# A change to a kernel

A Trainium2 kernel in raw Bass. Each change is traced through the code before it is run; then its result is given, and at the end why.

## The inputs

From the reference program:

~~~python
kernel_name = 'mk_gnn_resnorm_d2_gnn_r8_460da1'
~~~

The reference program's inputs, by name, type and shape:

~~~text
x: float32 [12500, 64]
src: int32 [400000]
dst: int32 [400000]
edge_attr_3: float32 [400000, 3]
L0_gnn_g: float32 [64, 192]
L0_gnn_mu: float32 [3, 3]
L0_gnn_sigma: float32 [3, 3]
L0_gnn_root_w: float32 [64, 64]
L0_gnn_bias: float32 [64]
L1_gnn_W_self1: float32 [64, 64]
L1_gnn_W_neigh1: float32 [64, 64]
L1_gnn_b1: float32 [64]
L1_gnn_W_self2: float32 [64, 64]
L1_gnn_W_neigh2: float32 [64, 64]
L1_gnn_b2: float32 [64]
~~~

## The kernel

This version passes the check below. Parts that the changes do not touch are left out, as marked.

~~~python
from contextlib import ExitStack
import concourse.bass as bass
from concourse import mybir
F32 = mybir.dt.float32
I32 = mybir.dt.int32
F16 = mybir.dt.float16
BF16 = mybir.dt.bfloat16
ALU = mybir.AluOpType
ACT = mybir.ActivationFunctionType
AX_X = mybir.AxisListType.X
P = 128
D = 64
K = 3
# ... lines 14 to 16 left out
NT = 98
KB = 32
W = 4
JW = P // W
NU = JW // 2
RU = 4
U = 4
CB = KB // U
HB = NT // 2
HP = NT + 1
GW = NT * W
CW = HP * W
NW = NT * JW
AW = K * D + 1
TW = 3 * D
PK = 4096
DT = 2
T4 = 16
# ... lines 35 to 40 stand in the diff
TW_ = T_X + 2 * JW + 2
LW = JW // 2
BIG = float(1 << 23)
PIECES = 14
PARTS = ((0, 26), (26, 24), (50, 24), (74, 24))
def gnn_kernel(nc, x, src, dst, attr, g, mu, sigma, root_w, bias, w_self1, w_neigh1, b1,
# ... lines 47 to 49 left out
    NB = NT * KB
    GE = KB * P
# ... lines 52 to 62 left out
    with ExitStack() as ctx:
        def sb(name, shape, dt=F32):
            return ctx.enter_context(nc.sbuf_tensor(name, shape, dt))
        def sem(name):
            return ctx.enter_context(nc.semaphore(name))
        rA = sb("rA", [P, NT * AW])
# ... lines 69 to 88 stand in the diff
        sq_nat = rA[0:NT, A * GE:(A + 1) * GE]
        wst = rA[:, 0:K * NB].rearrange("p (k b) -> p k b", k=K)
        w_nat = rB[0:NT, 0:K * GE].rearrange("p (k e) -> p k e", k=K)
# ... lines 92 to 95 left out
        src_st = rE[:, 0:NB].bitcast(I32)
        src_nat = rE[0:NT, o_src:o_src + GE]
        hi_st = rE[:, o_src:o_src + NB].bitcast(I32)
        dst_nat = rE[0:NT, o_dst:o_dst + GE]
        hit_t = rE[0:NT, o_dst:o_dst + KB * NT].rearrange("p (k t) -> p k t", t=NT)
        hit_j = rE[0:NT, o_dst + KB * NT:o_dst + KB * NT + KB * JW].rearrange("p (k j) -> p k j", j=JW)
        sel = rE[0:NT, o_dst:o_dst + JW * JW].rearrange("p (e j) -> p e j", j=JW)
        sel2 = rE[0:NT, o_dst + JW * JW:o_dst + 2 * JW * JW].rearrange("p (e j) -> p e j", j=JW)
        o = o_dst + KB * (NT + JW)
        tabf, rank = rE[:, o:o + TW_], rE[:, o + TW_:o + TW_ + JW]
        o += TW_ + JW
        hist = rE[:, o:o + 2 * JW].rearrange("p (c j) -> p c j", c=2)
        tb = rE[:, o + 2 * JW:o + 8 * JW].rearrange("p (k j) -> p k j", j=JW)
        o += 8 * JW
# ... lines 110 to 116 stand in the diff
        ring = rA[:, 0:2 * NT * P // 2].bitcast(BF16).rearrange("p (s h n) -> p s h n", s=2, n=P)
        x_all = rE[:, 600:600 + NT * D].rearrange("p (t d) -> p t d", d=D)
        o = 600 + NT * D
        cat0 = rE[:, o:o + 2048].rearrange("p (s t c) -> p s t c", s=2, t=4)
# ... lines 121 to 127 stand in the diff
        catT = gcol[:, 256:256 + 2 * P].rearrange("p (s c) -> p s c", s=2)
        tot = gcol[:, 512:512 + 2 * D].rearrange("p (s d) -> p s d", s=2)
# ... lines 130 to 138 left out
        cols = sb("cols", [P, 2, 4, KB])
# ... lines 140 to 148 left out
        iota = sb("iota", [P, P])
# ... lines 150 to 154 left out
        tile128 = sb("tile128", [P, NT])
# ... lines 156 to 162 left out
        zero = sb("zero", [P, 2 * P], BF16)
        local = sb("local", [P, CB])
# ... lines 165 to 174 left out
        sca = sb("sca", [P, 2, KB])
        scb = sb("scb", [P, 2, KB])
# ... lines 177 to 179 left out
        wi = sb("wi", [P, 2, KB], I32)
        wf = sb("wf", [P, 2, KB])
        cf = sb("cf", [P, 2, U])
        ci = sb("ci", [P, 2, U], I32)
        both, behind2, merged_i, parts_i, parts = sca, bmx, winw, wi, wf
        win_p = bmn
        pw = [ctx.enter_context(nc.psum_tensor(f"pw{i}", [P, 2, 512], F32)) for i in range(4)]
        pb = [pw[i // 2][:, i % 2, :] for i in range(8)]
        pu = [pw[0], pw[1], pw[3]]
        sums = pb[4]
        s_load = {k: sem(f"s_load_{k}") for k in ("src", "dst", "attr")}
        s_pad = sem("s_pad")
        s_const = sem("s_const")
        s_pre = sem("s_pre")
        s_wt = sem("s_wt")
# ... lines 195 to 215 left out
        s_tick = [sem(f"s_tick{k}") for k in range(5)]
        a_idx = [sem(f"a_idx{s}") for s in range(2)]
# ... lines 218 to 226 stand in the diff
        a_list = sem("a_list")
        a_hand = sem("a_hand")
# ... lines 229 to 231 left out
        a_evac = sem("a_evac")
# ... lines 233 to 237 left out
        x_add = sem("x_add")
        f_dig = sem("f_dig")
        f_st = [sem(f"f_st{k}") for k in range(len(PARTS))]
        f_step = sem("f_step")
# ... lines 242 to 258 left out
        dn = [{k: sem(f"d{n}_{k}") for k in ("sum", "cat", "tr", "ca", "mm", "post", "sd", "out0", "out1", "T")}
# ... lines 260 to 267 left out
        def evacuate(eng, n, done):
# ... lines 269 to 272 left out
            (eng.copy if eng is nc.scalar else eng.tensor_copy)(o, i).then_inc(done, 1)
# ... lines 274 to 282 left out
        NORM = ((11, 0, 28), (18, 28, 56), (25, 56, 84), (27, 84, NT))
# ... lines 284 to 288 left out
        def _(sp):
# ... lines 290 to 353 left out
            for part, (base, n) in enumerate(PARTS):
                end = part == len(PARTS) - 1
# ... lines 356 to 373 left out
            for part, (base, n) in enumerate(PARTS):
                sp.reg_mov(sent[part], 1)
                with sp.Fori(0, tiles[n], 1) as c:
# ... lines 377 to 380 left out
                    sp.sem_inc(s_tick[4], 1)
# ... lines 382 to 390 left out
            for part in range(len(PARTS)):
                sp.wait_ge(f_st[part], sp.snap(sent[part], min_val=1, max_val=1 << 24))
                sp.sem_inc(s_tick[4], 1)
# ... lines 394 to 412 left out
        def _(pool):
            pool.iota(iota[:], [[1, P]], base=0, channel_multiplier=0, allow_small_or_imprecise_dtypes=True).then_inc(s_const, 1)
            pool.wait_ge(s_const, 1)
            pool.iota(pidx[:], [[1, 1]], base=0, channel_multiplier=1, allow_small_or_imprecise_dtypes=True).then_inc(s_const, 1)
            pool.wait_ge(s_const, 2)
            pool.iota(iperm[:], [[1, NT], [NT, W]], base=0, channel_multiplier=0, allow_small_or_imprecise_dtypes=True).then_inc(s_const, 1)
            pool.wait_ge(s_const, 3)
            pool.iota(tile128[:], [[P, NT]], base=0, channel_multiplier=0, allow_small_or_imprecise_dtypes=True).then_inc(s_const, 1)
            pool.wait_ge(s_const, 4)
            pool.iota(tile_g[:], [[-GW * JW, NT]], base=0, channel_multiplier=0, allow_small_or_imprecise_dtypes=True).then_inc(s_const, 1)
            pool.wait_ge(s_const, 5)
# ... lines 424 to 435 stand in the diff
                                out=gath[:, s, u * CB + b, :], out_offset=None, in_=x,
                                in_offset=bass.IndirectOffsetOnAxis(ap=idx[:, s, u * CB + b:u * CB + b + 1], axis=0),
                            ).then_inc(a_g[s][u], 16)
        @block.scalar
        def _(act):
# ... lines 441 to 454 left out
            for j in range(K * A):
# ... lines 456 to 459 left out
            act.wait_ge(s_sq, 2 * K * A)
            for k in range(K):
                act.activation(w_nat[:, k, :], w_nat[:, k, :], ACT.Exp).then_inc(s_nat[2 + k], 1)
            for n in range(2 * QUADS, FIELDS * QUADS):
# ... lines 464 to 477 stand in the diff
                for u in range(U):
                    ahead = u < U - 1 or not last
# ... lines 480 to 492 stand in the diff
                        act.copy(stage[:, s, :, j * 2 * W:(j + 1) * 2 * W].rearrange("p h (w n) -> p w h n", w=2),
                                 pu[j % 3][:, :, 0:CW].rearrange("p w (h n) -> p w h n", n=W)).then_inc(a_evac, 1)
                        if ahead:
                            rows(s2, u2, jj)
# ... lines 497 to 502 stand in the diff
                for s in range(2):
# ... lines 504 to 506 left out
            def deviation_of(b, lo, hi):
                act.wait_ge(e_st, b + 1)
                act.activation(stat[:, 2, lo:hi], stat[:, 1, lo:hi], ACT.Sqrt, bias=eps_t[:], scale=1.0 / D).then_inc(e_sd, 1)
            def rows_of(c):
                s, n = c % 2, min(4, NT - 4 * c)
                act.copy(cat0[:, s, 0:n, K * D:2 * P], x_all[:, 4 * c:4 * c + n, :]).then_inc(e_xc, 1)
# ... lines 513 to 516 left out
            for c in range(25):
# ... lines 518 to 521 left out
                for h in range(2):
                    ins = act.copy(catT0[:, s, h, 0:n, :], pb[2 * s + h][:, 0:n * P].rearrange("p (t q) -> p t q", q=P))
                ins.then_inc(e_ca, 1)
# ... lines 525 to 536 left out
            for n in range(2):
# ... lines 538 to 541 left out
                def transposed(t, s):
                    act.wait_ge(m["tr"], t + 3)
                    act.wait_ge(m["mm"], t + 1)
                    act.copy(catT[:, s, :], pb[2 + s][:, 0:P]).then_inc(m["ca"], 1)
# ... lines 546 to 565 left out
        def _(pe):
# ... lines 567 to 590 left out
            for c in range(2):
                pe.wait_ge(s_hit, c + 1)
                for k in range(KB):
                    t = pe.matmul(pb[6 + c][0:NT, 0:JW], hit_t[:, k, :], hit_j[:, k, :], start=(k == 0), stop=(k == KB - 1))
                t.then_inc(s_hist, 1)
            pe.wait_ge(s_pre_t, 1)
            pe.matmul(pb[5][0:NT, 0:2], tri[0:NT, :], top[0:NT, :], start=True, stop=True).then_inc(s_tile, 1)
            pe.wait_ge(s_same, 1)
            pe.matmul(pb[4][0:NT, 256:257], ones_t, same_p[:, 0:1], start=True, stop=True).then_inc(s_same, 1)
# ... lines 600 to 602 left out
            pe.wait_ge(s_evv, done_dve(FIELDS * QUADS - 1))
            pe.wait_ge(s_tabw, 1)
# ... lines 605 to 618 stand in the diff
            def part_of(word, c, size, top):
                v = pe.snap(word, min_val=0, max_val=(1 << 24) - 1)
                return pe.snap(v // size if c else v % size, min_val=1, max_val=top)
            def pairs(bank, many, slot, before):
                ins = pe.matmul(bank[:, 0:1], zero[:, 0:P], zero[:, 0:1], start=True, stop=False, skip_group_check=True)
                if before is not None:
                    ins.then_inc(before, 1)
                with pe.Fori(0, many, 1):
                    q = pe.snap(xr, min_val=1, max_val=1 << 24)
                    r = slot(q)
                    pe.wait_ge(x_rdy, q)
                    for b in range(2):
                        ins = pe.matmul(bank[:, 0:CW], lo1h[:, bass.ds(r, 1), :, b].rearrange("p o c -> p (o c)"),
                                        comp[:, bass.ds(r, 1), b, :].rearrange("p o c -> p (o c)"), start=False, stop=False,
                                        skip_group_check=True)
                    ins.then_inc(x_used, 1)
                    pe.reg_add(xr, xr, 1)
            def rest(many):
                pe.wait_ge(x_add, pe.snap(xk, min_val=1, max_val=1 << 24))
                pairs(pb[5], many, lambda q: q % RU + RU, None)
                pe.reg_add(xk, xk, 1)
            def chunk(t, s, u):
                if u == 0:
                    pe.wait_ge(a_col, 32 * t + 33)
# ... lines 643 to 662 stand in the diff
                elif n >= 3:
                    pe.wait_ge(a_evac, t * NU + n)
            def unit(t, n, pairs_w):
                evacuated(t, n)
                pe.wait_ge(a_pair, t * NU + (n + 1))
                for w in range(2):
                    if pairs_w == 0:
                        r = 2 * n % (2 * RU)
                        ins = pe.matmul(pu[n % 3][:, w, 0:CW], lo_flat[:, r, w, :], comp[:, r, w, :], start=True, stop=True)
                        if n % (NU // U) == 2 and w == 0:
                            ins.then_inc(a_chunk, 1)
                    for p in range(pairs_w):
                        r = ((2 * n + w) * pairs_w + p) % (2 * RU)
                        for b in range(2):
                            ins = pe.matmul(pu[n % 3][:, w, 0:CW], lo1h[:, r, :, b], comp[:, r, b, :],
                                            start=(p == b == 0), stop=(p == pairs_w - 1 and b == 1))
                            if n % (NU // U) == 2 and w == p == b == 0:
                                ins.then_inc(a_chunk, 1)
                ins.then_inc(a_used, 1)
            def next_of(t):
                return pe.snap((t + 1) % 2, min_val=0, max_val=1)
            def first_tile(t):
                s = pe.snap(t % 2, min_val=0, max_val=1)
                pe.wait_ge(a_col, 32 * t + 33)
                pe.sem_inc(s_tick[0], 1)
                for u in range(U):
                    if u % 2 == 0:
                        pe.load(many_w, tab[0:1, bass.ds(s * TW_ + (T_X + u // 2 * LW), LW)])
                    for n in range(u * NU // U, (u + 1) * NU // U):
                        evacuated(t, n)
                        pe.sem_inc(s_tick[0], 1)
# ... lines 694 to 698 left out
                        if n % (NU // U) == 1:
# ... lines 700 to 706 left out
                pe.sem_inc(a_list, 1)
            def tile_counts(t, pairs_w, late=True):
                s = pe.snap(t % 2, min_val=0, max_val=1) if not isinstance(t, int) else t % 2
                for u in range(U):
                    for n in range(u * NU // U, (u + 1) * NU // U):
                        unit(t, n, pairs_w)
                        if late and n == 2 // max(1, pairs_w) - 1:
                            listed(next_of(t) if not isinstance(t, int) else 1 - t % 2)
                        if n % (NU // U) == 1:
                            chunk(t, s, u)
                pe.reg_mov(xw, words[T_X - T_TILES])
                pe.reg_mov(xn, words[T_XT - T_TILES])
            with pe.Fori(0, DT, 1) as i:
                first_tile(i)
            tile_counts(DT, 2, late=False)
            with pe.Fori(0, T4 - DT - 1, 1) as i:
                tile_counts(i + (DT + 1), 2)
            with pe.Fori(0, TM - T4, 1) as i:
                tile_counts(i + T4, 1)
            with pe.Fori(0, NT - 1 - TM, 1) as i:
                tile_counts(i + TM, 0)
            tile_counts(NT - 1, 0)
            listed((NT - 1) % 2)
            pe.wait_ge(s_bound, 1)
            pe.matmul(pb[5][0:1, 0:P], bound[:, 0:1], ident[:], start=True, stop=True).then_inc(s_bound, 1)
            pe.wait_ge(s_cfg, 5)
            planes = pe.value_load(cfg[0:1, 2:3], min_val=1, max_val=3)
            wins = pe.value_load(cfg[0:1, 3:4], min_val=1, max_val=JW)
            tiles = {n: pe.value_load(cfg[0:1, f:f + 1], min_val=1, max_val=n) for n, f in FIX.items()}
            fixed = pe.alloc_register("fixed")
            pe.reg_mov(fixed, 16)
            for part, (base, n) in enumerate(PARTS):
                with pe.Fori(0, tiles[n], 1):
                    pe.wait_ge(f_tab, pe.snap(fixed, min_val=16, max_val=16 * NT + 16))
                    pe.sem_inc(s_tick[0], 1)
# ... lines 742 to 751 left out
            def turned(c):
# ... lines 753 to 757 left out
                for h in range(2):
                    for t in range(n):
                        ins = pe.transpose(pb[2 * s + h][:, t * P:(t + 1) * P], cat0[:, s, t, h * P:(h + 1) * P], ident[:])
                ins.then_inc(e_tr, 1)
            def weighted(c):
# ... lines 763 to 766 left out
                for t in range(n):
                    for h in range(2):
                        ins = pe.matmul(pb[6 + s][:, t * D:(t + 1) * D], catT0[:, s, h, t, :], w0[:, h, :],
                                        start=(h == 0), stop=(h == 1))
                ins.then_inc(e_mm, 1)
# ... lines 772 to 780 left out
            for n in range(2):
# ... lines 782 to 788 left out
                def dense(t, s):
                    pe.wait_ge(m["sum"], t + 1)
                    pe.matmul(pb[s][:, 0:1], zero[:, 0:P], zero[:, 0:1], start=True, stop=False, skip_group_check=True)
                    with pe.Fori(0, planes, 1):
                        v = pe.snap(ready[s], min_val=16, max_val=1 << 24)
                        for h in range(2):
                            pe.wait_ge(d_ld[s][h], v)
                            for k in range(HB):
                                hi = h * HB + k
                                ins = pe.matmul(pb[s][:, 0:TW], ring[:, s, hi, :], table[:, hi].rearrange("p c d -> p (c d)"),
# ... lines 799 to 821 left out
        def _(dve):
# ... lines 823 to 899 left out
            for c in range(2):
                ins = V.tensor_scalar(inner[0:NT, c, :], inner[0:NT, c, :], top[0:NT, c:c + 1], None, ALU.max)
# ... lines 902 to 932 left out
            for c in range(2):
                V.tensor_copy(sca[0:NT, c, :], pb[6 + c][0:NT, 0:JW])
                ins = V.tensor_copy(hist[0:NT, c, :], pb[6 + c][0:NT, 0:JW])
# ... lines 936 to 950 left out
            for c in range(2):
                ins = V.tensor_scalar(upto[:, c, :], upto[:, c, :], pb[5][0:NT, c:c + 1], None, ALU.add)
            link(ins)
            first, pairs, flag, at, code, rest = [tb[0:NT, k, :] for k in range(6)]
# ... lines 955 to 1008 left out
            V.tensor_copy(iota_h[:], iota[:])
            V.tensor_scalar(win_p[:], iota[:, 0:JW], float(GW * P), None, ALU.mult)
            V.memset(comp[:].rearrange("p r b c -> p (r b) c")[:, :, GW:CW], 1.0)
            V.memset(gr[:], -1.0e6)
            V.memset(lr[:], -1.0)
            V.memset(wgath[:, :, :, K * D:AW], 1.0).then_inc(a_ones, 1)
            V.memset(bound[:], 0.0)
            dve.wait_ge(s_outw, 16 * K)
            dve.wait_ge(s_eva, done_act(FIELDS * QUADS - 1))
# ... lines 1018 to 1040 stand in the diff
                                locol[:, bass.ds(b, 2)][:, None, :].broadcast_to([P, P, 2]), ALU.is_equal)
                for h in range(2):
                    out_c = comp[:, r, h, 0:GW] if one else comp[:, bass.ds(r, 1), h, 0:GW].rearrange("p o c -> p (o c)")
                    if isinstance(base, float):
                        ins = V.tensor_scalar(out_c, iperm[:], base, gcol[:, bass.ds(b + h, 1)], ALU.add, ALU.is_equal)
                    else:
                        ins = V.tensor_scalar(out_c, iperm[:], gcol[:, bass.ds(b + h, 1)], base, ALU.subtract, ALU.is_equal)
                return ins
            def ones_at(r, j, at, even):
                V.tensor_tensor(lo1h[:, r], iota_2[:], lr[:, None, bass.ds(even, 2)].broadcast_to([P, P, 2]), ALU.is_equal)
                for h in range(2):
                    ins = V.tensor_scalar(comp[:, r, h, 0:GW], iperm[:], float(GW * j), gr[:, bass.ds(at + h, 1)],
# ... lines 1053 to 1064 left out
            def rest_used():
                dve.wait_ge(x_used, dve.snap(xr, min_val=1, max_val=1 << 24) + (2 * RU - 1))
            words = [dve.alloc_register(f"word{k}") for k in range(T_X + 2)]
# ... lines 1068 to 1072 left out
            def words_of(t, s):
                dve.wait_ge(a_col, t * 32 + 33)
# ... lines 1075 to 1100 stand in the diff
            def at_hand(t, pairs_w):
                dve.wait_ge(a_pair, t * NU)
# ... lines 1103 to 1109 left out
            def merge(t):
                dve.wait_ge(a_col, t * 32 + 33)
                dve.sem_inc(s_tick[3], 1)
# ... lines 1113 to 1118 left out
                V.tensor_scalar(gr[:, 0:AT1], gcol[:, bass.ds(b0, AT1)], tile_base(t), float(P), ALU.add, ALU.mult).then_inc(a_mrg, 1)
# ... lines 1120 to 1122 left out
                for j in range(JW):
# ... lines 1124 to 1126 left out
                    ins = V.tensor_copy(both[:, :, j], gr[:, bass.ds(at, 2)])
                ins.then_inc(a_mrg, 1)
                step(3)
                V.tensor_tensor(both[:], both[:], win_p[:, None, :].broadcast_to([P, 2, JW]), ALU.subtract).then_inc(a_mrg, 1)
                step(4)
                V.tensor_scalar(behind2[:], both[:, 0, :], 0.0, BIG, ALU.is_lt, ALU.mult).then_inc(a_mrg, 1)
# ... lines 1133 to 1140 left out
            def merged_counts(t, last=False):
                s = slot_of(t)
                dve.wait_ge(a_pair, t * NU)
# ... lines 1144 to 1146 left out
                for u in range(U):
                    for n in range(u * NU // U, (u + 1) * NU // U):
                        dve.wait_ge(a_used, t * NU + (n + 1))
                        r = 2 * n % (2 * RU)
                        for w in range(2):
                            j = 2 * n + w
                            V.tensor_scalar(lo_flat[:, r, w, :], iota_h[:], parts[:, 1, j:j + 1], None, ALU.is_equal)
                            ins = V.tensor_scalar(comp[:, r, w, 0:GW], iperm[:], parts[:, 0, j:j + 1], None, ALU.is_equal)
                        ins.then_inc(a_pair, 1)
# ... lines 1156 to 1165 left out
            def base_of(t):
                V.tensor_scalar(wbase[:], win_g[:], tile_base(t), None, ALU.add).then_inc(a_base, 1)
                dve.wait_ge(a_base, t + 1)
                dve.sem_inc(s_tick[3], 1)
# ... lines 1170 to 1172 left out
            def first_tile(t):
# ... lines 1174 to 1186 left out
                dve.wait_ge(a_evac, t * NU + (NU + 2))
                dve.sem_inc(s_tick[3], 1)
                bound_of(t, s)
            def listed(t, s):
                with dve.Fori(0, dve.snap(xn, min_val=1, max_val=JW), 1) as e:
                    v = dve.snap(xw[0], min_val=JW, max_val=(1 << 24) - 1)
                    j = dve.snap(v % JW, min_val=0, max_val=JW - 1)
                    b0, many = dve.snap(xw[1], min_val=0, max_val=NB), dve.snap(v // JW, min_val=1, max_val=NB // 2)
                    dve.wait_ge(a_used, t * NU + (NU + RU))
                    dve.sem_inc(s_tick[3], 1)
                    rest_of(b0, many, wbase[:, bass.ds(j, 1)])
                    dve.load(xw, tab[0:1, bass.ds(s * TW_ + e * 2 + (T_X + 2), 2)])
                    rest_used()
                    dve.wait_ge(a_evac, t * NU + (NU + 2))
                    counts = stage[:, bass.ds(s, 1), :, bass.ds(j * W, W)].rearrange("p o h n -> p (o h) n")
                    V.tensor_tensor(counts, pb[5][:, 0:CW].rearrange("p (h n) -> p h n", n=W), counts, ALU.add).then_inc(x_add, 1)
                    dve.reg_add(xk, xk, 1)
                dve.wait_ge(x_add, dve.snap(xk, min_val=1, max_val=1 << 24))
                bound_of(t, s)
            def tile_counts(t, pairs_w, late=True):
                s = slot_of(t)
                words_of(t, s)
                at_hand(t, pairs_w)
                if not late:
                    base_of(t)
                for u in range(U):
                    for n in range(u * NU // U, (u + 1) * NU // U):
                        dve.wait_ge(a_used, t * NU + (n + 1 + RU - RU // pairs_w))
                        for w in range(2):
# ... lines 1216 to 1221 left out
                            for p in range(pairs_w):
                                ins = ones_at((j * pairs_w + p) % (2 * RU), j, at + 2 * p, even + 2 * p)
                        ins.then_inc(a_pair, 1)
# ... lines 1225 to 1234 left out
            dve.wait_ge(x_used, dve.snap(xr, min_val=1, max_val=1 << 24) + (2 * RU - 1))
            dve.sem_inc(a_pair, DT * NU)
# ... lines 1237 to 1239 left out
            dve.wait_ge(a_used, T4 * NU + RU)
            for _ in range(22):
                dve.sem_inc(s_tick[3], 1)
            with dve.Fori(0, TM - T4, 1) as i:
                tile_counts(i + T4, 1)
            dve.wait_ge(a_pair, TM * NU)
            merge(TM)
            for _ in range(1):
                dve.sem_inc(s_tick[3], 1)
            with dve.Fori(0, NT - 1 - TM, 1) as i:
# ... lines 1250 to 1256 stand in the diff
            V.tensor_copy(bound[:, 0:1], stat[:, 0, 0:1]).then_inc(s_bound, 1)
            dve.wait_ge(s_bound, 2)
            link(V.tensor_reduce(stat[0:1, 0, 0:1], pb[5][0:1, 0:P], AX_X, ALU.max))
            link(V.tensor_scalar(stat[0:1, 0, 0:1], stat[0:1, 0, 0:1], 256.0, None, ALU.is_ge))
            for f, n in [(f, n) for n, f in FIX.items()] + [(2, 3), (3, JW), (4, PIECES)]:
                V.tensor_scalar(cfg[0:1, f:f + 1], stat[0:1, 0, 0:1], float(n - 1), 1.0, ALU.mult, ALU.add).then_inc(s_cfg, 1)
# ... lines 1263 to 1274 left out
            for part, (base, n) in enumerate(PARTS):
                dve.sem_inc(f_st[part], 1)
                dve.reg_mov(sent, 1)
                with dve.Fori(0, tiles[n], 1) as c:
# ... lines 1279 to 1281 left out
                    dve.sem_inc(s_tick[3], 1)
                    dve.wait_ge(f_tab, dve.snap(fixed, min_val=16, max_val=16 * NT + 16))
                    dve.sem_inc(s_tick[3], 1)
                    with dve.Fori(0, wins, 1) as cw:
# ... lines 1286 to 1290 left out
                        V.tensor_tensor(fbase[:], tile_g[:, bass.ds(v, 1)], win_g[:, bass.ds(w, 1)], ALU.add).then_inc(f_step, 1)
                        dve.wait_ge(f_step, q)
                        dve.sem_inc(s_tick[3], 1)
                        rest_of(dve.snap(word % PK, min_val=0, max_val=NB - 2), dve.snap(word // PK, min_val=1, max_val=NB // 2), fbase[:])
                        rest_used()
                        V.tensor_copy(f0, pb[5][:, 0:GW]).then_inc(f_step, 1)
                        dve.wait_ge(f_step, q + 1)
                        V.tensor_tensor(r1, pb[5][:, 0:GW], f0, ALU.subtract).then_inc(f_step, 1)
                        dve.wait_ge(f_step, q + 2)
                        digits = [stage[:, k, 0:NT, bass.ds(w * W, W)] for k in range(2)]
                        left = r1.rearrange("p (h n) -> p h n", n=W)
                        V.tensor_copy(digits[0], left).then_inc(f_step, 1)
                        dve.wait_ge(f_step, q + 3)
                        V.tensor_tensor(digits[1], left, digits[0], ALU.subtract).then_inc(x_add, 1)
                        dve.reg_add(xk, xk, 1)
                        dve.reg_add(step, step, 4)
                        dve.wait_ge(x_add, dve.snap(xk, min_val=1, max_val=1 << 24))
                        dve.sem_inc(s_tick[3], 1)
                    dve.sem_inc(f_dig, 1)
                    dve.reg_add(fixed, fixed, 16)
# ... lines 1311 to 1313 left out
                dve.sem_inc(s_tick[3], 1)
# ... lines 1315 to 1320 left out
            def scale(c, s, n):
                if c >= 2:
                    dve.wait_ge(e_tr, c - 1)
                V.tensor_tensor(cat0[:, s, 0:n, 0:K * D], acc[:, 4 * c:4 * c + n, 0:K * D],
                                rcnt[:, 4 * c:4 * c + n, None].broadcast_to([P, n, K * D]), ALU.mult).then_inc(e_cat, 1)
            def biased(c, s, n):
                dve.wait_ge(e_mm, c + 1)
                V.tensor_tensor(z0[:, s, 0:n, :], pb[6 + s][:, 0:n * D].rearrange("p (t d) -> p t d", d=D),
                                bias_t[:, 0:1, :].broadcast_to([P, n, D]), ALU.add).then_inc(e_z, 1)
            def residual(c, s, n):
                dve.wait_ge(e_y, c + 1)
                V.tensor_tensor(acc[:, 4 * c:4 * c + n, 0:D], y0[:, s, 0:n, :], x_all[:, 4 * c:4 * c + n, :], ALU.add).then_inc(e_res, 1)
            def normed_part(b, part):
                _, lo, hi = NORM[b]
# ... lines 1335 to 1338 left out
                if part == 0:
                    dve.wait_ge(e_res, (hi + 3) // 4)
                    dve.wait_ge(e_cat, (hi + 3) // 4)
# ... lines 1342 to 1345 left out
                elif part == 2:
                    link(V.tensor_tensor(h1, h0, h0, ALU.mult))
                    V.tensor_reduce(stat[:, 1, lo:hi], h1, AX_X, ALU.add).then_inc(e_st, 1)
# ... lines 1349 to 1378 left out
            for n in range(2):
                m = dn[n]
                table = (T1, T2)[n]
                dve.sem_inc(m["sum"], 2)
# ... lines 1383 to 1387 left out
                    V.tensor_reduce(tot[:, s, :], pb[s][:, 0:TW].rearrange("p (c d) -> p d c", c=3), AX_X, ALU.add).then_inc(m["sum"], 1)
# ... lines 1389 to 1398 left out
                def hidden(t, s, i):
                    dve.wait_ge(m["mm"], t + 3)
                    V.tensor_tensor(zt, pb[4 + s][:, 0:D], bias_t[:, 1, :], ALU.add).then_inc(d_st, 1)
# ... lines 1402 to 1405 left out
                    V.scalar_tensor_tensor(rt, zt, 0.0, piece_of(T2, t, 0), ALU.max, ALU.subtract).then_inc(d_st, 1)
# ... lines 1407 to 1409 left out
                    V.tensor_tensor(piece_of(T2, t, 2), rt, piece_of(T2, t, 1), ALU.subtract).then_inc(m["post"], 1)
                def normed(t, s, i):
# ... lines 1412 to 1421 left out
                    dve.sem_inc(s_tick[3], 1)
# ... lines 1423 to 1427 left out
                    V.tensor_scalar(ot[:, s, :], ht, bag[:, 0:1], rs, ALU.subtract, ALU.mult).then_inc(m["post"], 1)
# ... lines 1429 to 1441 left out
        "L1_gnn_W_self1", "L1_gnn_W_neigh1", "L1_gnn_b1", "L1_gnn_W_self2", "L1_gnn_W_neigh2", "L1_gnn_b2"]
def kernel(**inputs):
# ... lines 1444 to 1450 stand in the diff
        arrays[f"in_{name}"] = a
        args.append(nc.dram_tensor(f"in_{name}", a.shape, mybir.dt.from_np(a.dtype), kind="ExternalInput").ap())
# ... lines 1453 to 1457 left out
~~~

## The check

Each version is built for the chip and then run in the instruction-level simulator with its race detector on. The run must end, and the outputs must be finite and agree with the reference within bounds. A version can fail by a data race, a semaphore race, a deadlock, NaN or inf, wrong values, a read of memory that it has not written, or a refusal by the build. The simulator fills memory that was never written with NaN and refuses most reads of bytes that still belong to an earlier tile.

## Change 1, to the kernel above

~~~diff
--- before.py
+++ after.py
@@ -35,6 +35,10 @@
 TM = 48
 AT1, AT2 = 40, 104
 LP = AT2 + 8
+SB = 256
+RE = 13896
+ROWS = (1, 2, 1, 0)
+RB = sum(ROWS)
 T_WIN, T_B0, T_CHUNK, T_TILES, T_XT = 0, 11, 12, 12 + U, 12 + U + U // 2
 PO = 256
 T_X = T_XT + 1
@@ -69,20 +73,20 @@
         rB = sb("rB", [P, 2 * HP * P // 2])
         gcol = sb("gcol", [P, NB + 2])
         locol = sb("locol", [P, NB + 2], BF16)
-        rE = sb("rE", [P, 12872])
+        rE = sb("rE", [P, RE])
         acc = rA[:].rearrange("p (t a) -> p t a", a=AW)
         stage = rB[:].bitcast(BF16).rearrange("p (s h n) -> p s h n", s=2, n=P)
         gath = rE[:, 0:2 * KB * D].rearrange("p (s b d) -> p s b d", s=2, d=D)
         o = 2 * KB * D
         wgath = rE[:, o:o + 2 * CB * AW].rearrange("p (s b a) -> p s b a", s=2, a=AW)
         o += 2 * CB * AW
-        onehot = rE[:, o:o + CB * P].rearrange("p (b n) -> p b n", n=P)
-        o += CB * P
+        onehot = rE[:, o:o + 2 * CB * P].rearrange("p (s b n) -> p s b n", s=2, n=P)
+        o += 2 * CB * P
         comp = rE[:, o:o + RU * 4 * CW // 2].bitcast(F16).rearrange("p (r b c) -> p r b c", r=2 * RU, b=2)
         o_lo = o + RU * 4 * CW // 2
         lo1h = rE[:, o_lo:o_lo + RU * 4 * P // 2].bitcast(F16).rearrange("p (r c b) -> p r c b", r=2 * RU, b=2)
         lo_flat = rE[:, o_lo:o_lo + RU * 4 * P // 2].bitcast(F16).rearrange("p (r w c) -> p r w c", r=2 * RU, w=2)
-        assert o_lo + RU * 4 * P // 2 <= 12872
+        assert o_lo + RU * 4 * P // 2 <= RE
         o_src = 2 * KB * D
         o_dst = o
         attr_nat = rA[0:NT, 0:A * GE].rearrange("p (e a) -> p e a", a=A)
@@ -110,7 +114,7 @@
         wj = rE[:, o:o + 2 * KB].bitcast(I32).rearrange("p (c k) -> p c k", c=2)
         wg = rE[:, o + 2 * KB:o + 4 * KB].rearrange("p (c k) -> p c k", c=2)
         near, rel, place = [rE[:, o + k * JW:o + (k + 1) * JW] for k in range(3)]
-        assert o + 4 * KB <= 12872
+        assert o + 4 * KB <= RE
         dst_col = gcol[:, 0:NB]
         T1 = rB[:, 0:NT * TW // 2].bitcast(BF16).rearrange("p (t c d) -> p t c d", c=3, d=D)
         T2 = rE[:, 0:NT * TW // 2].bitcast(BF16).rearrange("p (t c d) -> p t c d", c=3, d=D)
@@ -121,7 +125,7 @@
         catT0 = rE[:, o + 2048:o + 4096].rearrange("p (s h t c) -> p s h t c", s=2, h=2, t=4)
         z0 = rE[:, o + 4096:o + 4608].rearrange("p (s t d) -> p s t d", s=2, d=D)
         y0 = rE[:, o + 4608:o + 5120].rearrange("p (s t d) -> p s t d", s=2, d=D)
-        assert o + 5120 <= 12872
+        assert o + 5120 <= RE
         f0 = rE[:, 0:GW // 2].bitcast(BF16)
         r1 = rE[:, 200:200 + GW]
         cat = gcol[:, 0:2 * P].rearrange("p (s c) -> p s c", s=2)
@@ -218,9 +222,11 @@
         a_col = sem("a_col")
         a_g = [[sem(f"a_g{s}{u}") for u in range(U)] for s in range(2)]
         a_wg = sem("a_wg")
+        a_wgd = sem("a_wgd")
+        a_land = sem("a_land")
         a_loc = sem("a_loc")
-        a_oh = sem("a_oh")
-        a_comb = sem("a_comb")
+        a_oh = [sem(f"a_oh{s}") for s in range(2)]
+        a_comb = [sem(f"a_comb{s}") for s in range(2)]
         a_add = sem("a_add")
         a_base = sem("a_base")
         a_chunk = sem("a_chunk")
@@ -424,12 +430,15 @@
             pool.iota(win_g[:], [[-GW, JW]], base=0, channel_multiplier=0, allow_small_or_imprecise_dtypes=True).then_inc(s_const, 1)
             pool.wait_ge(s_v, H_DONE)
             pool.wait_ge(s_src, 16)
-            pool.sem_inc(a_wg, 4 * 2 * U)
+            pool.sem_inc(a_wg, 2 * U)
+            pool.sem_inc(a_wgd, 2 * U)
             with pool.Fori(0, NT // 2, 1) as i:
                 for s in range(2):
                     pool.wait_ge(a_idx[s], 16 * (i + 1))
                     for u in range(U):
-                        pool.wait_ge(a_wg, 8 * U * i + (4 * U * s + 4 * u + 4))
+                        pool.wait_ge(a_wg, 2 * U * i + (U * s + u + 1))
+                        pool.sem_inc(s_tick[1], 1)
+                        pool.wait_ge(a_wgd, 2 * U * i + (U * s + u + 1))
                         pool.sem_inc(s_tick[1], 1)
                         for b in range(CB):
                             pool.indirect_dma_start(
@@ -464,14 +473,15 @@
                 if on_act(n):
                     evacuate(act, n, s_eva)
             act.sem_inc(a_evac, 2)
-            act.sem_inc(a_chunk, 1)
+            act.sem_inc(a_chunk, 2)
             def rows(s, u, v):
-                for b in range(2 * v, 2 * v + 2):
+                for b in range(sum(ROWS[:v]), sum(ROWS[:v + 1])):
                     bb = u * CB + b
                     for k in range(K):
                         ins = act.activation(wgath[:, u % 2, b, k * D:(k + 1) * D], gath[:, s, bb, :], ACT.Copy,
                                              scale=cols[:, s, 1 + k, bb:bb + 1])
-                ins.then_inc(a_wg, 1)
+                    if b == RB - 1:
+                        ins.then_inc(a_wg, 1)
             def windows(i, s, last):
                 act.wait_ge(a_st[s], 16 * i + 1)
                 act.sem_inc(s_tick[2], 1)
@@ -480,13 +490,13 @@
                     s2, u2 = (s, u + 1) if u < U - 1 else (1 - s, 0)
                     i2 = i if (u < U - 1 or s == 0) else i + 1
                     if ahead:
-                        act.wait_ge(a_chunk, 2 * U * i + (U * s + u + 1))
+                        act.wait_ge(a_chunk, 2 * U * i + (U * s + u + 2))
                         act.sem_inc(s_tick[2], 1)
                         if u2 == 0:
                             act.wait_ge(a_col, 64 * i2 + (32 * s2 + 33))
                             act.sem_inc(s_tick[2], 1)
                         act.wait_ge(a_g[s2][u2], 16 * CB * (i2 + 1))
-                        act.sem_inc(s_tick[2], 1)
+                        act.sem_inc(a_land, 1)
                     for jj in range(4):
                         j = 4 * u + jj
                         act.wait_ge(a_used, 2 * NU * i + (s * NU + j + RU + 1))
@@ -497,6 +507,7 @@
             act.wait_ge(a_ones, 1)
             act.wait_ge(a_col, 33)
             act.wait_ge(a_g[0][0], 16 * CB)
+            act.sem_inc(a_land, 1)
             for v in range(4):
                 rows(0, 0, v)
             with act.Fori(0, NT // 2 - 1, 1) as i:
@@ -605,14 +616,16 @@
             pe.sem_inc(a_used, RU)
             pe.sem_inc(x_used, 2 * RU)
             pe.sem_inc(x_add, 1)
-            pe.matmul(sums[:, 0:AW], zero[:, 0:P], zero[:, 0:AW], start=True, stop=True).then_inc(a_comb, 2)
-            oh = pe.alloc_register("oh")
+            for k in range(2):
+                pe.matmul(sums[:, k * SB:k * SB + AW], zero[:, 0:P], zero[:, 0:AW], start=True, stop=True).then_inc(a_comb[k], 1)
+            oh = [pe.alloc_register(f"oh{k}") for k in range(2)]
             xr = pe.alloc_register("xr")
             xk = pe.alloc_register("xk")
             many_w = [pe.alloc_register(f"many{k}") for k in range(LW)]
             xw = pe.alloc_register("xw")
             xn = pe.alloc_register("xn")
-            pe.reg_mov(oh, 1)
+            for k in range(2):
+                pe.reg_mov(oh[k], 1)
             pe.reg_mov(xr, 1)
             pe.reg_mov(xk, 1)
             words = [pe.alloc_register(f"word{k}") for k in range(T_X + 1 - T_TILES)]
@@ -643,20 +656,19 @@
                     pe.sem_inc(s_tick[0], 1)
                     pe.load(words, tab[0:1, bass.ds(s * TW_ + T_TILES, T_X + 1 - T_TILES)])
                 many = part_of(words[u // 2], u % 2, P, NT)
-                pe.wait_ge(a_wg, 4 * U * t + (8 * U + 4 * u + 4))
+                pe.wait_ge(a_wg, U * t + (2 * U + u + 1))
                 pe.sem_inc(s_tick[0], 1)
+                pe.wait_ge(a_wgd, U * t + (2 * U + u + 1))
+                pe.sem_inc(s_tick[0], 1)
+                side = u % 2
                 with pe.Fori(0, many, 1):
-                    k = pe.snap(oh, min_val=1, max_val=1 << 24)
-                    pe.wait_ge(a_add, k + 1)
-                    pe.sem_inc(s_tick[0], 1)
-                    for h in range(2):
-                        pe.wait_ge(a_oh, 2 * k + h)
-                        for b in range(CB // 2):
-                            bb = h * (CB // 2) + b
-                            ins = pe.matmul(sums[:, 0:AW], onehot[:, bb, :], wgath[:, u % 2, bb, :],
-                                            start=(bb == 0), stop=(bb == CB - 1))
-                        ins.then_inc(a_comb, 1)
-                    pe.reg_add(oh, oh, 1)
+                    k = pe.snap(oh[side], min_val=1, max_val=1 << 24)
+                    pe.wait_ge(a_oh[side], k + 1)
+                    for bb in range(CB):
+                        ins = pe.matmul(sums[:, side * SB:side * SB + AW], onehot[:, side, bb, :], wgath[:, side, bb, :],
+                                        start=(bb == 0), stop=(bb == CB - 1))
+                    ins.then_inc(a_comb[side], 1)
+                    pe.reg_add(oh[side], oh[side], 1)
             def evacuated(t, n):
                 if n == 0:
                     pe.wait_ge(a_evac, t * NU + 2)
@@ -1018,23 +1030,27 @@
             dve.wait_ge(s_evv, done_dve(FIELDS * QUADS - 1))
             link(V.memset(rA[:], 0.0))
             dve.sem_inc(a_add, 1)
-            dve.sem_inc(a_oh, 1)
+            for k in range(2):
+                dve.sem_inc(a_oh[k], 1)
             ck = dve.alloc_register("ck")
-            prev = dve.alloc_register("prev")
+            cs = [dve.alloc_register(f"cs{k}") for k in range(2)]
+            prev = [dve.alloc_register(f"prev{k}") for k in range(2)]
             xr = dve.alloc_register("xr")
             xk = dve.alloc_register("xk")
             many_w = [dve.alloc_register(f"many{k}") for k in range(LW)]
             xw = [dve.alloc_register(f"xw{k}") for k in range(2)]
             xn = dve.alloc_register("xn")
             dve.reg_mov(ck, 1)
-            dve.reg_mov(prev, 0)
+            for k in range(2):
+                dve.reg_mov(prev[k], 0)
+                dve.reg_mov(cs[k], 1)
             dve.reg_mov(xr, 1)
             dve.reg_mov(xk, 1)
-            def add_sums(k):
-                dve.wait_ge(a_comb, 2 * k)
+            def add_sums(k, side):
+                dve.wait_ge(a_comb[side], dve.snap(cs[side], min_val=1, max_val=1 << 24))
                 dve.wait_ge(a_add, k)
-                a = acc[:, bass.ds(dve.snap(prev, min_val=0, max_val=NT - 1), 1), :].rearrange("p t a -> p (t a)")
-                V.tensor_tensor(a, sums[:, 0:AW], a, ALU.add).then_inc(a_add, 1)
+                a = acc[:, bass.ds(dve.snap(prev[side], min_val=0, max_val=NT - 1), 1), :].rearrange("p t a -> p (t a)")
+                V.tensor_tensor(a, sums[:, side * SB:side * SB + AW], a, ALU.add).then_inc(a_add, 1)
             def ones_of(r, b, base):
                 one = isinstance(r, int)
                 V.tensor_tensor(lo1h[:, r] if one else lo1h[:, bass.ds(r, 1)].rearrange("p o c b -> p (o c) b"), iota_2[:],
@@ -1075,26 +1091,33 @@
                 dve.sem_inc(s_tick[3], 1)
                 dve.load(words, tab[0:1, bass.ds(s * TW_, T_X + 2)])
             def prepare(t, s, u):
+                dve.wait_ge(a_land, U * t + (u + 1))
+                dve.sem_inc(s_tick[3], 1)
+                dve.wait_ge(a_chunk, U * t + (u + 1))
+                dve.sem_inc(s_tick[3], 1)
+                n, side = CB - RB, u % 2
+                here = cols[:, bass.ds(s, 1), :, u * CB:(u + 1) * CB].rearrange("p o f b -> p (o f) b")
+                V.tensor_tensor(wgath[:, side, RB:CB, 0:K * D].rearrange("p b (k d) -> p b k d", d=D),
+                                gath[:, bass.ds(s, 1), u * CB + RB:(u + 1) * CB, :].rearrange("p o b d -> p (o b) d")[:, :, None, :]
+                                .broadcast_to([P, n, K, D]),
+                                here[:, 1:1 + K, RB:CB].rearrange("p k b -> p b k")[:, :, :, None].broadcast_to([P, n, K, D]),
+                                ALU.mult).then_inc(a_wgd, 1)
                 first = part_of(words[T_CHUNK + u], 0, P, 0, NT - 1)
                 many = part_of(words[T_CHUNK + u], 1, P, 1, NT)
                 with dve.Fori(0, many, 1) as c:
                     k = dve.snap(ck, min_val=1, max_val=1 << 24)
                     tile = nc.s_assert_within(first + c, 0, NT - 1,
                                               skip_runtime_bounds_check_because="first + many <= NT")
-                    for h in range(2):
-                        lo, hi = h * (CB // 2), (h + 1) * (CB // 2)
-                        dve.wait_ge(a_comb, 2 * k + (h - 1))
-                        if h == 0:
-                            dve.wait_ge(a_oh, 2 * k - 1)
-                            V.tensor_scalar(local[:], cols[:, bass.ds(s, 1), 0, u * CB:(u + 1) * CB].rearrange("p o b -> p (o b)"),
-                                            tile128[:, bass.ds(tile, 1)], None, ALU.subtract).then_inc(a_loc, 1)
-                            dve.wait_ge(a_loc, k)
-                        else:
-                            add_sums(k)
-                            dve.reg_mov(prev, tile)
-                        V.tensor_tensor(onehot[:, lo:hi, :], iota[:, None, :].broadcast_to([P, CB // 2, P]),
-                                        local[:, lo:hi, None].broadcast_to([P, CB // 2, P]),
-                                        ALU.is_equal).then_inc(a_oh, 1)
+                    dve.wait_ge(a_oh[0], dve.snap(cs[0], min_val=1, max_val=1 << 24))
+                    dve.wait_ge(a_oh[1], dve.snap(cs[1], min_val=1, max_val=1 << 24))
+                    V.tensor_scalar(local[:], here[:, 0, :], tile128[:, bass.ds(tile, 1)], None, ALU.subtract).then_inc(a_loc, 1)
+                    add_sums(k, side)
+                    dve.wait_ge(a_loc, k)
+                    V.tensor_tensor(onehot[:, side], iota[:, None, :].broadcast_to([P, CB, P]),
+                                    local[:, :, None].broadcast_to([P, CB, P]),
+                                    ALU.is_equal).then_inc(a_oh[side], 1)
+                    dve.reg_mov(prev[side], tile)
+                    dve.reg_add(cs[side], cs[side], 1)
                     dve.reg_add(ck, ck, 1)
             def tile_base(t):
                 return tile_g[:, t:t + 1] if isinstance(t, int) else tile_g[:, bass.ds(t, 1)]
@@ -1250,7 +1273,9 @@
                 merged_counts(i + TM)
             merged_counts(NT - 1, True)
             listed(NT - 1, (NT - 1) % 2)
-            add_sums(dve.snap(ck, min_val=1, max_val=1 << 24))
+            end = dve.snap(ck, min_val=1, max_val=1 << 24)
+            add_sums(end, 0)
+            add_sums(end + 1, 1)
             V.memset(x_all[:, NT - 1, :], 0.0).then_inc(e_clr, 1)
             dve.wait_ge(a_bnd, NT)
             link(V.tensor_reduce(stat[:, 0, 0:1], bound[:, 0:NT], AX_X, ALU.max))
@@ -1444,7 +1469,7 @@
     import numpy as np
     import concourse.bacc as bacc
     from concourse.bass_utils import run_bass_kernel_spmd
-    nc = bacc.Bacc("TRN2", target_bir_lowering=False, num_devices=1)
+    nc = bacc.Bacc("TRN2", target_bir_lowering=False, num_devices=1, dynamic_dma_scratch_size=8192)
     arrays, args = {}, []
     for name in _INS:
         a = np.ascontiguousarray(inputs[name])
~~~

### Trace

1. The diff, hunk by hunk.
   - Constants: `SB = 256`, `RE = 13896`, `ROWS = (1, 2, 1, 0)`, `RB = 4`.
   - `rE` grows by 1024 fp32 words. `onehot` gets two sides, so `comp`, `lo1h` and `o_dst` move up by 1024 words. The asserts use `RE`.
   - Semaphores: `a_wgd` and `a_land` are new; `a_oh` and `a_comb` become pairs.
   - Pool: `a_wg` counts once per chunk, with a second wait on `a_wgd`.
   - ACT: `rows` scales only blocks 0 to 3. `a_chunk` starts at 2. `a_land` is incremented once a gather has landed.
   - PE: two accumulators in `sums`, at columns 0 and 256. `chunk` runs one group of 8 matmuls on `side = u % 2` and drops its `a_add` wait.
   - DVE: `add_sums(k, side)`, with `prev` and `cs` per side. `prepare` scales blocks 4 to 7 and builds a whole `onehot` side. Two final adds.
   - Build: `dynamic_dma_scratch_size=8192`.

2. Layout of `rE` in words. `gath` takes 2*32*64 = 4096. `wgath` takes 2*8*193 = 3088, ending at 7184. `onehot` takes 2*8*128 = 2048, ending at 9232. `comp` takes 4*4*396/2 = 3168, ending at 12400. `lo1h` takes 1024, ending at 13424, within 13896.
   In the prologue `o_dst` = 9232. `KB * (NT + JW)` = 32*130 = 4160 gives 13392. `TW_` = 85 and `JW` = 32 give 13509, 8*32 gives 13765, and `4 * KB` gives 13893, within 13896. Both printed asserts hold. The growth is 4096 bytes per partition and the scratch is set to 8192 bytes. The Trainium skill gives 16 KiB for that carveout, so the total should shrink.

3. `a_wg` and `a_wgd`. Pool adds 8 to each. Its wait at i=0, s=1, u=3 is 8 and passes. At i=1, s=0, u=0 it is 9, which needs chunk 0 scaled by ACT and by DVE. PE waits `U * t + (2 * U + u + 1)`: 9 for chunk 0, 400 for chunk 391, and each producer gives 8 + 392 = 400.
   In `rows`, v=3 is an empty range, but the increment sits inside the loop at `b == RB - 1`, met at v=2. ACT writes rows 0:4 and DVE 4:8, which are disjoint. The counts close.

4. `a_land` and `a_chunk`. ACT gives `a_land` once before the loop and once for each `ahead`, so 392 in all; `prepare` at g = U*t+u waits g+1, at most 392.
   `a_chunk` starts at 2 and rises at unit n%4==2, after `chunk` at n%4==1. ACT, in window G for chunk G+1, waits G+2, so chunk G-1 has finished. `prepare` for g waits g+1, so chunk g-2 has finished. Both leave the `wgath` side free.
   Can it hang? The landing for chunk g is announced at the start of ACT's window g-1, before that window's evacuations, and needs only chunk g-2 from PE. No cycle shows in the printed lines. The placement of `prepare` in DVE's loops is left out.

5. Per-side counters. `a_comb[side]` starts at 1 from the zero matmul and `cs` starts at 1, so the first add puts zeros on `acc[0]`. For item j on a side, `a_comb[side] >= j` means j-1 items have finished. PE's `k` starts at 1 and it waits `a_oh[side] >= 2`, met by the first onehot.
   `a_add` starts at 1; `add_sums(k)` waits k; the end uses N+1 and N+2, after N and N+1 adds. These all close.

6. `local` and `onehot`. Before `local` is rewritten, both `a_oh` waits cover every earlier onehot. `a_loc >= k` orders the read. `onehot[side]` is rewritten after `add_sums` waited for the previous group on that side.
   Is the dropped `a_add` wait on PE needed? `add_sums(k, side)` now comes before the onehot write on DVE, and DVE is strict FIFO, so `a_oh[side]` at k+1 follows the read of the same columns. For the same side this closes.

7. New multiply operands. Output, `gath` and `cols` are each `[P, 4, 3, 64]`: three free dimensions, all SBUF and fp32, starting at partition 0. Three-dimensional patterns fit the tensor-tensor layout that the skill names for VectorE. `gath` has landed by `a_land`; `cols` is ordered by `words_of`'s `a_col` wait, if that call precedes every `prepare`, whose call sites are left out. The multiply is before the other reads of `cols` on DVE, so it is no later than the reads already covered.

8. Accumulation across sides. Both live in `sums = pb[4]`: side 0 in columns 0:193, side 1 in 256:449. Column 449 is below 512, so one bank holds both. A `start=True` on side 1 clears the written bits of the whole bank. PE runs each group of 8 to its end before the next, so no group is half done, and the data of side 0 stays. Values close.

9. Does anything keep DVE out of bank 4 while PE writes the other side? Take chunk 0 (side 0) with one item, then chunk 1 (side 1).
   DVE item 1: `add_sums(1, 0)`, then `onehot[0]`, raising `a_oh[0]` to 2. PE may now issue eight matmuls into `sums[:, 0:193]`.
   DVE item 2, in `prepare` with u=1: `a_chunk >= 2` is met by the initial 2; `a_land >= 2` concerns the gather. `a_oh[0] >= 2` and `a_oh[1] >= 1` are DVE's own. `add_sums(2, 1)` waits `a_comb[1] >= 1`, met by the zero matmul, and `a_add >= 2`, DVE's own. It then reads `sums[:, 256:449]`. None of these waits requires `a_comb[0]` to reach 2.

10. A middle trip, tile 10, u=2, g=42, side 0. `a_chunk >= 43` proves chunk 40. `a_comb[0] >= cs[0]` proves the last side-0 group, also chunk 40. By these two waits alone, chunk 41 (side 1) may still be running in PE when DVE reads side 0. PE's `pe.wait_ge(a_oh[side], k + 1)` orders it after its own onehot only, not after the next chunk's add.
    Could DVE's other waits between chunks, such as `a_used` for a unit after `chunk`, always cover it? `a_used` is pre-credited with `RU` = 4, and in the two-pair form the wait is `t * NU + (n + 1 + RU - RU // pairs_w)`, so it lags PE by two units; in the merged form `t * NU + (n + 1)` lags by four. Chunk u is issued after its second unit. Unit 4u+4 in the merged form proves units only through 4u, before chunk u. The order does not follow in general.

11. Is that a fault with disjoint columns? The skill's PSUM page says any two of TensorE, ScalarE and VectorE on one bank and quadrant at once raise a collision, whether they touch the same bytes or disjoint columns, and the rule is to guard by bank and quadrant, not address. Both accesses cover all 128 partitions. The other printed double buffers sit in different banks: `pb[2 + s]`, `pb[6 + s]`, `pu[n % 3]`. The old code held PE with `a_add` and DVE with `a_comb`, so one engine at a time used bank 4.

12. Tail. `add_sums(end, 0)` and `add_sums(end + 1, 1)` wait for both sides before `x_all[:, NT - 1, :]` (words 6808 to 6872, inside `wgath` side 1) is cleared. This closes.

13. Weighing. Space, counts, buffer reuse and arithmetic hold. What remains is DVE's read of one half of `pb[4]` unordered against PE's matmuls into the other half, possible at every chunk boundary. If conflicts are judged by bank, the forecast is a PSUM bank conflict; if only by bytes, the version would pass.

Verdict before the run: it fails with a data race (chance of passing: 42 in 100).

### Result

The version failed with a data race.

~~~text
PsumBankConflict: PSUM bank conflict (core 0): DVE READ(pw2) and the earlier PE WRITE(pw2) both use PSUM bank 4, partitions 0-31, and nothing orders them: the earlier instruction is PE instruction #3262 and engine DVE is only synchronized with PE instructions through #3254.
Prior Instruction I-5556 :  PE Matmult out=[dt.float32@pw2_set:[[1024, 128], [1, 193]]] in=[dt.float32@rE_set+5447:[[13896, 128], [1, 193]], dt.float32@rE_set+8080:[[13896, 128], [1, 128]]] start_tensor_calc=False stop_tensor_calc=True tile_size=(128, 128) tile_position=(0, 0)  update:S[a_comb0]++1
Current Instruction I-17821 : DVE TensorTensor out=[dt.float32@rA_set:R[DVE_tmp_17826][[18914, 128], [1, 193]]] in=[dt.float32@pw2_set+256:[[1024, 128], [1, 193]], dt.float32@rA_set:R[DVE_tmp_17826][[18914, 128], [1, 193]]] op=AluOpType.add  update:S[a_add]++1
~~~

## Trying a fix

Step 9 found this fault. The message's PE write updates `a_comb0` and covers side 0's 193 columns; the DVE read starts at `pw2_set+256`, side 1. Instructions #3254 and #3262 differ by eight, one group's matmuls. `add_sums` must wait for both sides.

~~~diff
--- before.py
+++ after.py
@@ -1048,5 +1048,6 @@
             dve.reg_mov(xk, 1)
             def add_sums(k, side):
-                dve.wait_ge(a_comb[side], dve.snap(cs[side], min_val=1, max_val=1 << 24))
+                for q in range(2):
+                    dve.wait_ge(a_comb[q], dve.snap(cs[q], min_val=1, max_val=1 << 24))
                 dve.wait_ge(a_add, k)
                 a = acc[:, bass.ds(dve.snap(prev[side], min_val=0, max_val=NT - 1), 1), :].rearrange("p t a -> p (t a)")
~~~

Each `cs[q]` counts the zero matmul and every onehot issued on that side, so both waits leave no group running in bank 4. The next group needs an onehot written after the add, which keeps PE out meanwhile. The old `2 * k` wait also covered the previous item, so a new deadlock is unlikely. Risks are one more register value on DVE and a hidden fault around `a_wgd`, `a_land` or the smaller DMA scratch. Chance of passing: 77 in 100.

The patched version passed the check.

The pass confirms that waiting on both `a_comb` counters puts DVE's read and PE's groups in order; the patched version was not run on a chip. It cures the fault and keeps both `onehot` sides. It gives up the overlap of an add with the other side's group, and that of the next `onehot` write too, because DVE writes `onehot[:, side]` only after `add_sums`. The second side of `onehot` is therefore no longer filled while a group runs. "`add_sums` must wait for both sides" is too strong: one bank per side would also meet the rule. That would take a further change, since the units (`pu`) and `rest` (`pb[5]`) already use the other seven banks. The call in `prepare` and the two final ones share the patched lines.

## Why change 1 failed

The deciding rule is on the Trainium skill's PSUM page: two engines in one bank and quadrant collide even at disjoint columns. Before the change, PE's `a_add` wait and DVE's `2 * k` wait on the single `a_comb` kept bank 4 to one engine at a time. A chip would be harmed whenever the accesses overlap: the page gives error 1004 and wrong reads.

The trace in hindsight. The forecast before the run was right. Steps 9 to 11 decided it, and they hold in what the verdict needs from them.

Step 4 is wrong that the landing for chunk g needs only chunk g-2 from PE: ACT first finishes window g-2, whose last evacuation waits on `a_used` for the unit after the one that raises `a_chunk`. Step 2 speaks of both printed asserts where three are printed; the third, 6872 + 5120 = 11992, also holds.

The placement of `prepare` is left out, so steps 4, 7, 9 and 10 rest partly on unseen lines; for step 9, the message shows that at least one such pair is unordered. Step 10 names tile 10, which runs the two-pair form, yet its closing example is the merged form. In the two-pair form unit 4u+4 proves units through 4u+2, after chunk u, so that trip is ordered, and "possible at every chunk boundary" in step 13 is too wide.

The result settles step 13's doubt: conflicts are judged by bank, not by bytes. The patched version's pass bears out the counts, the space and the smaller scratch as far as the check reaches.

To carry over. When one PSUM accumulator is split into two so that PE fills one half while DVE reads the other, check that the halves lie in different banks or in different 32-partition quadrants, or that a wait still orders the engines. Disjoint columns of one bank and quadrant are not enough.
